# A change to a kernel

A Trainium2 kernel in Tile. Each change is traced through the code before it is run; then its result is given, and at the end why.

## The inputs

From the reference program:

~~~python
kernel_name = 'mk_cond_resid_d1_seqx_r4_8c6c49'
_drawn_inputs = setup_inputs
def setup_inputs(seed: int=0):
    np.random.seed(seed)
    _w = jnp.asarray
    def _rec_inputs():
        import jax
        import jax.numpy as jnp
        _rk = jax.random.key(seed)
        x = -0.0002928 + 1 * jax.random.normal(jax.random.fold_in(_rk, 1), (64, 64, 256), jnp.float32)
        _lenS = 64 - jax.random.randint(jax.random.fold_in(_rk, 7), (64,), 0, max(1, 64 // 4) + 1, jnp.int32)
        _lenS2 = 64 - jax.random.randint(jax.random.fold_in(_rk, 8), (64,), 0, max(1, 64 // 4) + 1, jnp.int32)
        cond_256 = -0.106481 + 1.03144 * jax.random.normal(jax.random.fold_in(_rk, 11), (64, 64), jnp.float32)
        return (x, cond_256)
    x, cond_256 = _rec_inputs()
    def _L0_cond_setup():
        import jax, jax.numpy as jnp
        import numpy as np
        TOP_K = 2
        EPS = 1e-06
        B, S, H, G, E, M = (2, 512, 256, 64, 8, 512)
        key = jax.random.key(seed)
        ks = jax.random.split(key, 16)
        s_h = 1.0 / np.sqrt(H)
        s_g = 1.0 / np.sqrt(G)
        s_m = 1.0 / np.sqrt(M)
        return {'x': jax.random.normal(ks[0], (B, S, H), jnp.float32), 'genre_embed': jax.random.normal(ks[1], (B, 1, G), jnp.float32), 'rms_w': jnp.ones((H,), jnp.float32), 'wg_W': jax.random.normal(ks[2], (H, E), jnp.float32) * s_h, 'wg_b': jnp.zeros((E,), jnp.float32), 'gg_W': jax.random.normal(ks[3], (G, E), jnp.float32) * s_g, 'gg_b': jnp.zeros((E,), jnp.float32), 'W1': jax.random.normal(ks[4], (E, H, M), jnp.float32) * s_h, 'b1': jnp.zeros((E, M), jnp.float32), 'W2': jax.random.normal(ks[5], (E, M, M), jnp.float32) * s_m, 'b2': jnp.zeros((E, M), jnp.float32), 'W3': jax.random.normal(ks[6], (E, M, H), jnp.float32) * s_m, 'b3': jnp.zeros((E, H), jnp.float32)}
    _L0_cond_all = _L0_cond_setup()
    _L0_cond_in = {k: v for k, v in _L0_cond_all.items() if k in ('rms_w', 'wg_W', 'wg_b', 'gg_W', 'gg_b', 'W1', 'b1', 'W2', 'b2', 'W3', 'b3')}
    del _L0_cond_all
    return {'x': x, 'cond_256': cond_256, 'L0_cond_rms_w': _L0_cond_in['rms_w'], 'L0_cond_wg_W': _L0_cond_in['wg_W'], 'L0_cond_wg_b': _L0_cond_in['wg_b'], 'L0_cond_gg_W': _L0_cond_in['gg_W'], 'L0_cond_gg_b': _L0_cond_in['gg_b'], 'L0_cond_W1': _L0_cond_in['W1'], 'L0_cond_b1': _L0_cond_in['b1'], 'L0_cond_W2': _L0_cond_in['W2'], 'L0_cond_b2': _L0_cond_in['b2'], 'L0_cond_W3': _L0_cond_in['W3'], 'L0_cond_b3': _L0_cond_in['b3']}
def setup_inputs(seed=0):
    import zlib
    import numpy as np
    out = dict(_drawn_inputs(seed))
    spreads = {'L0_cond_rms_w': (1.0, 0.2),
     'L0_cond_wg_b': (0.0, 0.1),
     'L0_cond_gg_b': (0.0, 0.1),
     'L0_cond_b1': (0.0, 0.32),
     'L0_cond_b2': (0.0, 0.1),
     'L0_cond_b3': (0.0, 0.1)}
    factors = {}
    for name, (base, spread) in spreads.items():
        noise = np.random.default_rng([zlib.crc32(name.encode()), seed]).standard_normal(out[name].shape)
        drawn = base * np.exp(spread * noise) if base else spread * noise
        out[name] = jnp.asarray(drawn.astype(out[name].dtype))
    for name, factor in factors.items():
        out[name] = (out[name] * factor).astype(out[name].dtype)
    return out
~~~

## The kernel

This version passes the check below. Lines that stand in the diff are not repeated here, as marked.

~~~python
from contextlib import ExitStack
import concourse.bass as bass
import concourse.tile as tile
from concourse import mybir
from concourse.bass import ts
from concourse.masks import make_identity
from concourse._compat import with_exitstack
F32 = mybir.dt.float32
F16 = mybir.dt.float16
I32 = mybir.dt.int32
AF = mybir.ActivationFunctionType
ALU = mybir.AluOpType
AX = mybir.AxisListType
EPS = 1e-6
BIG = 3.0e38
@with_exitstack
def kernel_body(
    ctx: ExitStack,
    tc: tile.TileContext,
    x: bass.AP,
    cond: bass.AP,
    rms_w: bass.AP,
    wg_W: bass.AP,
    wg_b: bass.AP,
    gg_W: bass.AP,
    gg_b: bass.AP,
    W1: bass.AP,
    b1: bass.AP,
    W2: bass.AP,
    b2: bass.AP,
    W3: bass.AP,
    b3: bass.AP,
    out: bass.AP,
):
    nc = tc.nc
    V = nc.vector
    P = 128
    B, S, H = x.shape
    G = cond.shape[1]
    E, _, M = W1.shape
    NT = B * S
    NI = NT // P
    TPB = 4
    NG = NI // TPB
    HC = H // P
    MC = M // P
    REP = P // B
    TOPK = 2
    NA = 8
    GA = NA // TPB
    NB = NI - NA
    BT = 128
    NPAIR = NT * TOPK
    NREST = (NPAIR - TOPK * BT + E * (BT - 1)) // BT
    NSURE = (NPAIR - E * BT) // BT
    GC = 16
    NCH = TOPK * NI // GC
    xrows = x.rearrange("b s h -> (b s) h")
    orows = out.rearrange("b s h -> (b s) h")
    xr = xrows.rearrange("(p i) h -> p i h", p=P)
    our = orows.rearrange("(p i) h -> p i h", p=P)
    cwdA = tc.dram_tile([NT, E], F32, name="cwdA")
    cwdR = tc.dram_tile([NT, E], F32, name="cwdR")
    const = ctx.enter_context(tc.tile_pool(name="const", bufs=1))
    wall = ctx.enter_context(tc.tile_pool(name="wall", bufs=1))
    psum = ctx.enter_context(tc.tile_pool(name="psum", bufs=1, space=bass.MemoryType.PSUM))
    PB = [psum.tile([P, 512], F32, tag=f"pb{k}", name=f"pb{k}") for k in range(8)]
    def buf(pool, shape, name, dt=F32):
        return pool.tile(shape, dt, tag=name, name=name)
    rings = {}
    def ring(pool, shape, tag, bufs, b, dt=F32):
        if tag not in rings:
            rings[tag] = [buf(pool, shape, f"{tag}_{k}", dt) for k in range(bufs)]
        return rings[tag][b % bufs]
    rwT = const.tile([P, HC], F32, name="rwT")
    nc.scalar.dma_start(rwT, rms_w.rearrange("(c p) -> p c", p=P))
    wg_in = const.tile([P, HC, E], F32, name="wg_in")
    nc.scalar.dma_start(wg_in, wg_W.rearrange("(c p) e -> p c e", p=P))
    cond_sb = const.tile([B, G], F32, name="cond_sb")
    nc.scalar.dma_start(cond_sb, cond)
    gg_sb = const.tile([G + 2, E], F32, name="gg_sb")
    nc.scalar.dma_start(gg_sb[0:G, :], gg_W)
# ... lines 83 to 90 stand in the diff
    w3a = wall.tile([P, E, MC, H], F32, name="w3a")
    big = wall.tile([P, NG - GA, TPB, H], F32, name="big")
    bigf = big.rearrange("p j k h -> p (j k h)")
    hid = wall.tile([P, 4, MC, BT], F32, name="hid")
    ident = const.tile([P, P], F32, name="ident")
    make_identity(nc, ident)
    ones = const.tile([P, P], F32, name="ones")
    nc.gpsimd.memset(ones, 1.0)
    rank = const.tile([P, E], F32, name="rank")
    nc.gpsimd.iota(rank, [[-1, E]], base=E, channel_multiplier=0, allow_small_or_imprecise_dtypes=True)
    tri = const.tile([P, P], F32, name="tri")
    nc.gpsimd.affine_select(
        out=tri, in_=ones, pattern=[[1, P]], compare_op=ALU.is_gt, fill=0.0, base=0, channel_multiplier=-1
    )
    seg = const.tile([P, E, NB], F32, name="seg")
    nc.gpsimd.memset(seg, 1.0)
    nc.gpsimd.memset(seg[:, :, 0:1], 0.0)
    segA = const.tile([P, E, NA], F32, name="segA")
    nc.gpsimd.memset(segA, 1.0)
    nc.gpsimd.memset(segA[:, :, 0:1], 0.0)
    iotx = const.tile([P, P, GC], F16, name="iotx")
# ... lines 112 to 117 stand in the diff
    tok16 = const.tile([P, NI], F16, name="tok16")
    idxA = const.tile([P, E], I32, name="idxA")
    idxR = const.tile([P, NREST], I32, name="idxR")
    ebt = const.tile([P, NREST], I32, name="ebt")
    nex = const.tile([P, 1], I32, name="nex")
    vT = const.tile([P, 2, E, MC], F32, name="vT")
# ... lines 124 to 131 stand in the diff
    def t3(name, n):
        return buf(gx, [P, n, E], name)
# ... lines 134 to 350 stand in the diff
        V.tensor_tensor_scan(endb, ones[:, 0:E], nbf, 0.0, ALU.mult, ALU.add)
        V.tensor_scalar(nex, endb[:, E - 1 : E], float(-NSURE), None, ALU.add)
# ... lines 353 to 373 stand in the diff
        lo16, hi16 = t2("lo16", N2, F16), t2("hi16", N2, F16)
        V.tensor_copy(sli, slf)
        V.tensor_scalar(sub, sli, P - 1, None, ALU.bitwise_and)
# ... lines 377 to 427 stand in the diff
    def index(b):
        return idxA[:, b : b + 1] if b < E else idxR[:, b - E : b - E + 1]
    def fetch(dst, src, b):
        nc.gpsimd.indirect_dma_start(
            out=dst,
            out_offset=None,
            in_=src,
            in_offset=bass.IndirectOffsetOnAxis(ap=index(b), axis=0),
            bounds_check=NT - 1,
            oob_is_err=False,
# ... lines 438 to 450 stand in the diff
        tp = PB[4][:, 0 : HC * BT].rearrange("p (c t) -> p c t", c=HC)
        for c in range(HC):
            nc.tensor.transpose(tp[:, c, :], g[:, ts(c, P)], ident)
        xTb = ring(run, [P, HC, BT], "xTb", 2, b)
        V.tensor_copy(xTb, tp)
        xT[b] = xTb
    st1 = bigf[:, 0 : HC * M].rearrange("p (c m) -> p c m", c=HC)
    st3 = bigf[:, HC * M : HC * M + MC * H].rearrange("p (c h) -> p c h", c=MC)
    st2 = bigf[:, HC * M + MC * H :].rearrange("p (s c m) -> p s c m", s=2, c=MC)
    def stage_1(b):
        if b < E:
            ww[b] = [w1a[:, b], vT[:, :, b, :], w2a[:, b], w3a[:, b]]
            return
        loads, (e,) = nc.values_load_multi_w_load_instructions(
            ebt[0:1, b - E : b - E + 1],
            engines=[mybir.EngineType.DVE],
            min_val=0,
            max_val=E - 1,
            skip_runtime_bounds_check_because="a count of E - 1 comparisons",
        )
        for ld in loads:
            tc.keep_in_program_order(ld)
        e = ex[b] = bass.ds(e, 1)
        w1 = st1
        bb = ring(run, [P, 2, MC], "bb", 3, b)
        V.tensor_copy(w1, w1a[:, e].rearrange("p e c m -> p (e c) m"))
        V.tensor_copy(bb.unsqueeze(2), vT[:, :, e])
        ww[b] = [w1, bb, None, None]
    def stage_2(b):
        if b < E:
            return
        w2 = st2[:, b % 2]
        V.tensor_copy(w2, w2a[:, ex[b]].rearrange("p e c m -> p (e c) m"))
        ww[b][2] = w2
    def stage_3(b):
        cg = cgs.pop(b)
        bc = ring(run, [P, H], "bc", 2, b)
        if b < E:
            cw, b3e = cg[:, b : b + 1], b3_sb[:, b, :]
        else:
            e = ex.pop(b)
            w3 = st3
            V.tensor_copy(w3, w3a[:, e].rearrange("p e c m -> p (e c) m"))
            ww[b][3] = w3
            cw = ring(run, [P, 1], "cw", 3, b)
            V.tensor_copy(cw, cg[:, e])
            b3e = b3_sb[:, e].rearrange("p e h -> p (e h)")
        V.tensor_scalar(bc, b3e, cw, None, ALU.mult)
        ww[b] += [cw, bc]
    def layer1(b):
        w1, bb = ww[b][0:2]
        xTb = xT.pop(b)
        h1 = hid[:, b % 2]
        for m in range(MC):
            ph = PB[m][:, 0:BT]
            for c in range(HC):
                nc.tensor.matmul(
                    ph, lhsT=w1[:, c, ts(m, P)], rhs=xTb[:, c, :], start=(c == 0), stop=(c == HC - 1)
                )
            nc.scalar.activation(h1[:, m, :], ph, AF.Relu, bias=bb[:, 0, m : m + 1])
        h1s[b] = h1
    def layer2(b):
        _, bb, w2 = ww[b][0:3]
        h1 = h1s.pop(b)
        h2 = hid[:, 2 + b % 2]
        for n in range(MC):
            ph = PB[n][:, 0:BT]
            for m in range(MC):
                nc.tensor.matmul(
                    ph, lhsT=w2[:, m, ts(n, P)], rhs=h1[:, m, :], start=(m == 0), stop=(m == MC - 1)
                )
            nc.scalar.activation(h2[:, n, :], ph, AF.Relu, bias=bb[:, 1, n : n + 1])
        h2s[b] = h2
    def layer3(b):
        w3, cw, bc = ww.pop(b)[3:6]
        h2 = h2s.pop(b)
        y = ring(run, [P, H], "y", 2, b)
        po = PB[5][:, 0:H]
        for n in range(MC):
            nc.tensor.matmul(po, lhsT=h2[:, n, :], rhs=w3[:, n, :], start=(n == 0), stop=(n == MC - 1))
        V.scalar_tensor_tensor(y, po, cw, bc, ALU.mult, ALU.add)
        add = nc.gpsimd.indirect_dma_start(
            out=orows,
            out_offset=bass.IndirectOffsetOnAxis(ap=index(b), axis=0),
            in_=y,
            in_offset=None,
            bounds_check=NT - 1,
            oob_is_err=False,
# ... lines 539 to 548 stand in the diff
                a.ins.name,
                mybir.DependencyInfo(mybir.DependencyClass.Sync, mybir.DependencyReason.DATA),
# ... lines 551 to 591 stand in the diff
        min_val=0,
# ... lines 593 to 599 stand in the diff
    kept = (ww, xT, h1s, h2s, ex, cgs)
    state = [{k: list(v) if isinstance(v, list) else v for k, v in d.items()} for d in kept]
    done = list(adds)
    for k in tc.Switch(nextra, NREST - NSURE + 1, hint="tail"):
        for d, old in zip(kept, state):
            d.clear()
            d.update({b: list(v) if isinstance(v, list) else v for b, v in old.items()})
        adds[:] = done
        for s in range(CUT, SURE + k + 2):
            step(s, SURE + k)
_INS = [
    "x", "cond_256", "L0_cond_rms_w", "L0_cond_wg_W", "L0_cond_wg_b", "L0_cond_gg_W", "L0_cond_gg_b",
    "L0_cond_W1", "L0_cond_b1", "L0_cond_W2", "L0_cond_b2", "L0_cond_W3", "L0_cond_b3",
]
_OUTS = [((64, 64, 256), "float32")]
def kernel(**inputs):
    import numpy as _np
    import concourse.bacc as _bacc
    import concourse.tile as _tile
    from concourse import mybir as _mybir
    from concourse.bass_utils import run_bass_kernel_spmd as _run
    nc = _bacc.Bacc("TRN2", target_bir_lowering=False, num_devices=1)
    arrays, args = {}, []
    for name in _INS:
        a = _np.ascontiguousarray(inputs[name])
        arrays[f"in_{name}_dram"] = a
        args.append(nc.dram_tensor(f"in_{name}_dram", a.shape, _mybir.dt.from_np(a.dtype), kind="ExternalInput").ap())
    for i, (shape, dtype) in enumerate(_OUTS):
        dt = _mybir.dt.from_np(_np.dtype(dtype))
        args.append(nc.dram_tensor(f"out_{i}_dram", shape, dt, kind="ExternalOutput").ap())
    with _tile.TileContext(nc) as tc:
        kernel_body(tc, *args)
    r = _run(nc, [arrays], core_ids=[0])
    got = tuple(r.results[0][f"out_{i}_dram"] for i in range(len(_OUTS)))
    return got[0]
~~~

## The check

Each version is built for the chip and then run in the instruction-level simulator with its race detector on. The run must end, and the outputs must be finite and agree with the reference within bounds. A version can fail by a data race, a semaphore race, a deadlock, NaN or inf, wrong values, a read of memory that it has not written, or a refusal by the build. The simulator fills memory that was never written with NaN and refuses most reads of bytes that still belong to an earlier tile. Tile gives a tile its slot at its first write; tiles of one tag take their slots in the order in which the code first writes them, while other ready work may be reordered; a deadlock over slots is found when the kernel is built. The race detector takes semaphore waits and drains, with what follows from them, as order. Queue order serves between TensorE's matmuls and transposes, except in the row-tile case below; on another engine it does not order a compute instruction's write after an earlier compute instruction's read, whatever the distance. It also counts as data races, when nothing orders them, two engines on one PSUM bank and 32-partition quadrant, reads included; two matmuls from different row tiles of one tiling mode into one bank and quadrant; and two Pool instructions in which different Q7 cores both read or both write the same 16 partitions, the cores being counted from each operand's start partition. A wait on an engine's compute instruction covers its earlier compute instructions. Most reads of SBUF or PSUM bytes last written under another tensor's name are refused, padding included.

## Change 1, to the kernel above

~~~diff
--- before.py
+++ after.py
@@ -83,8 +83,6 @@
     nc.scalar.dma_start(gg_sb[G : G + 1, :], gg_b.unsqueeze(0))
     nc.scalar.dma_start(gg_sb[G + 1 : G + 2, :], wg_b.unsqueeze(0))
     vecs = const.tile([2 * E * MC, P], F32, name="vecs")
-    nc.scalar.dma_start(vecs[0 : E * MC, :], b1.rearrange("e (c p) -> (e c) p", p=P))
-    nc.scalar.dma_start(vecs[E * MC : 2 * E * MC, :], b2.rearrange("e (c p) -> (e c) p", p=P))
     b3_sb = const.tile([P, E, H], F32, name="b3_sb")
     w1a = wall.tile([P, E, HC, M], F32, name="w1a")
     w2a = wall.tile([P, E, MC, M], F32, name="w2a")
@@ -112,6 +110,10 @@
     nc.gpsimd.iota(iotx, [[1, P], [0, GC]], base=0, channel_multiplier=0, allow_small_or_imprecise_dtypes=True)
     iot = const.tile([P, NREST], F32, name="iot")
     nc.gpsimd.iota(iot, [[1, NREST]], base=0, channel_multiplier=0, allow_small_or_imprecise_dtypes=True)
+    OFFA = NT // 2 - 4
+    assert OFFA % NI >= NA
+    toka = const.tile([P, NA], F32, name="toka")
+    nc.gpsimd.iota(toka, [[1, NA]], base=-OFFA, channel_multiplier=NI, allow_small_or_imprecise_dtypes=True)
     tokc = const.tile([P, NI], F32, name="tokc")
     nc.gpsimd.iota(tokc, [[1, NI]], base=-NT // 2, channel_multiplier=NI, allow_small_or_imprecise_dtypes=True)
     tokv = const.tile([P, NI], F32, name="tokv")
@@ -124,8 +126,6 @@
     xin = [big[:, j % (NG - GA)] for j in range(NG)]
     def load_x(j):
         nc.sync.dma_start(xin[j], xr[:, ts(j, TPB), :])
-    for j in range(NG - GA):
-        load_x(j)
     gx = ctx.enter_context(tc.tile_pool(name="gx", bufs=1))
     def t2(name, n, dt=F32):
         return buf(gx, [P, n], name, dt)
@@ -134,217 +134,252 @@
     def te(name, dt=F32):
         return buf(gx, [P, E], name, dt)
     cw8B = t3("cw8B", NI)
-    nc.gpsimd.memset(cw8B, 0.0)
-    nc.gpsimd.dma_start(cwdA.rearrange("(p i) e -> p i e", p=P)[:, NA:NI, :], cw8B[:, NA:NI, :])
-    warm = te("warm")
-    nc.scalar.activation(warm, ones[:, 0:E], AF.Sqrt)
-    wg_sb = gx.tile([P, HC, 32], F32, name="wg_sb")
-    V.memset(wg_sb, 0.0)
-    for c in range(HC):
-        V.tensor_scalar(wg_sb[:, c, 0:E], wg_in[:, c, :], rwT[:, c : c + 1], None, ALU.mult)
-    V.tensor_scalar(tokv, tokc, 0.0, None, ALU.is_ge)
-    V.tensor_tensor(tokv, tokv, tokc, ALU.add)
-    V.tensor_copy(tok16, tokv)
-    cps = PB[6][0:G, 0:B]
-    nc.tensor.transpose(cps, cond_sb, ident[:B, :B])
-    condT = gx.tile([G + 2, B, REP], F32, name="condT")
-    V.memset(condT[G : G + 2, :, :], 1.0)
-    for r in range(REP):
-        V.tensor_copy(condT[0:G, :, r], cps)
-    gps = PB[6][:, 64 : 64 + E]
-    nc.tensor.matmul(gps, lhsT=condT.rearrange("g b r -> g (b r)"), rhs=gg_sb, start=True, stop=True)
-    ggate = gx.tile([P, E], F32, name="ggate")
-    V.tensor_copy(ggate, gps)
-    ss = gx.tile([P, NI], F32, name="ss")
-    graw = gx.tile([P, NI, E], F32, name="graw")
-    tps = [0]
-    def squares(i):
-        sq = ring(gx, [P, H], "sq", 1, i)
-        nc.scalar.activation(sq, xin[i // TPB][:, i % TPB, :], AF.Square, accum_out=ss[:, i : i + 1])
-    def gates(j0, nq, evacs):
-        gT_ps = PB[3]
-        for q in range(nq):
-            j = j0 + q
-            for c in range(HC):
-                n = tps[0]
-                tps[0] += 1
-                tp = PB[n % 3]
-                for k in range(TPB):
-                    nc.tensor.transpose(tp[:, ts(k, P)], xin[j][:, k, ts(c, P)], ident)
-                xTc = hid[:, n % 2].rearrange("p c t -> p (c t)")
-                if evacs[c] == "V":
-                    V.tensor_copy(xTc, tp)
-                else:
-                    nc.scalar.copy(xTc, tp)
-                nc.tensor.matmul(
-                    gT_ps[32 * q : 32 * q + 32, :],
-                    lhsT=wg_sb[:, c, :],
-                    rhs=xTc,
-                    start=(c == 0),
-                    stop=(c == HC - 1),
-                )
+    warm, ggate = te("warm"), te("ggate")
+    wg_sb = buf(gx, [P, HC, 32], "wg_sb")
+    condT = buf(gx, [G + 2, B, REP], "condT")
+    ss = t2("ss", NI)
+    graw = t3("graw", NI)
+    gTs = buf(gx, [P, TPB * P], "gTs")
+    ohA = buf(gx, [P, P, GC], "hotA", F16)
+    sqs = {"A": buf(gx, [P, H], "sqA", F16), "V": buf(gx, [P, H], "sqV", F16)}
+    TB = [PB[k] for k in (0, 1, 2, 5)]
+    def squares(i, eng):
+        xi = xin[i // TPB][:, i % TPB, :]
+        if eng == "A":
+            nc.scalar.activation(sqs[eng], xi, AF.Square, accum_out=ss[:, i : i + 1])
+        else:
+            V.tensor_tensor_reduce(sqs[eng], xi, xi, 1.0, 0.0, ALU.mult, ALU.add, ss[:, i : i + 1])
+    def turn(j, c, n, eng):
+        tp, xTc = TB[n], hid[:, n].rearrange("p c t -> p (c t)")
+        for k in range(TPB):
+            nc.tensor.transpose(tp[:, ts(k, P)], xin[j][:, k, ts(c, P)], ident)
+        if eng == "V":
+            V.tensor_copy(xTc, tp)
+        else:
+            nc.scalar.copy(xTc, tp)
+    def gates(c, bufs):
+        for q, n in enumerate(bufs):
+            nc.tensor.matmul(
+                PB[3][32 * q : 32 * q + 32, :],
+                lhsT=wg_sb[:, c, :],
+                rhs=hid[:, n].rearrange("p c t -> p (c t)"),
+                start=(c == 0),
+                stop=(c == HC - 1),
+            )
+    def upright(nq):
         R = 32 * nq
-        gT = ring(gx, [P, TPB * P], "gTs", 1, 0)
-        V.tensor_copy(gT[0:R, :], gT_ps[0:R, :])
+        nc.scalar.copy(gTs[0:R, :], PB[3][0:R, :])
         gtp = PB[4][:, 0 : TPB * R].rearrange("p (k r) -> p k r", k=TPB)
         for k in range(TPB):
-            nc.tensor.transpose(gtp[:, k], gT[0:R, ts(k, P)], ident[0:R, 0:R])
-        V.tensor_copy(
-            graw[:, j0 * TPB : (j0 + nq) * TPB, :].rearrange("p (q k) e -> p q k e", q=nq),
-            gtp.rearrange("p k (q e) -> p q k e", q=nq)[:, :, :, 0:E],
-        )
-    def route(i0, i1, z):
-        n = i1 - i0
-        W = n * E
-        def over_e(t):
-            return t.unsqueeze(2).to_broadcast([P, n, E])
-        def over_i(t):
-            return t.unsqueeze(1).to_broadcast([P, n, E])
-        var, root, y, t, rstd = (t2(f"{a}{z}", n) for a in ("var", "root", "y", "t", "rstd"))
-        V.tensor_scalar(var, ss[:, i0:i1], 1.0 / H, EPS, ALU.mult, ALU.add)
-        nc.scalar.activation(root, var, AF.Sqrt)
-        V.reciprocal(y, root)
-        V.tensor_tensor(t, var, y, ALU.mult)
-        V.tensor_tensor(t, t, y, ALU.mult)
-        V.tensor_scalar(t, t, -0.5, 1.5, ALU.mult, ALU.add)
-        V.tensor_tensor(rstd, y, t, ALU.mult)
-        yield 7 * n
-        gate = t3(f"gate{z}", n)
-        V.tensor_tensor(gate, graw[:, i0:i1, :], over_e(rstd), ALU.mult)
-        yield W
-        V.tensor_tensor(gate, gate, over_i(ggate), ALU.add)
-        yield W
-        m1, m2, top = (t2(f"{a}{z}", n) for a in ("m1", "m2", "top"))
-        V.tensor_reduce(m1, gate, AX.X, ALU.max)
-        yield W
-        w = t3(f"w{z}", n)
-        nc.gpsimd.tensor_tensor(w, gate, over_e(m1), ALU.subtract)
-        nc.scalar.activation(w, w, AF.Exp)
-        def pick(g, m, sc):
-            V.tensor_tensor(sc, g, over_e(m), ALU.is_equal)
-            yield W
-            V.tensor_tensor(sc, sc, over_i(rank), ALU.mult)
-            yield W
-            V.tensor_reduce(top, sc, AX.X, ALU.max)
-            yield W
-            V.tensor_tensor(sc, sc, over_e(top), ALU.is_equal)
-            yield W
-        oh1, oh2 = t3(f"oh1{z}", n), t3(f"oh2{z}", n)
-        yield from pick(gate, m1, oh1)
-        left = t3(f"left{z}", n)
-        V.scalar_tensor_tensor(left, oh1, -BIG, gate, ALU.mult, ALU.add)
-        yield W
-        V.tensor_reduce(m2, left, AX.X, ALU.max)
-        yield W
-        yield from pick(left, m2, oh2)
-        mask, inc = buf(gx, [P, E, n], f"mask{z}"), buf(gx, [P, E, n], f"inc{z}")
-        V.tensor_tensor(mask.rearrange("p e i -> p i e"), oh1, oh2, ALU.add)
-        yield W
-        V.tensor_tensor_scan(
-            inc.rearrange("p e i -> p (e i)"),
-            (segA if n == NA else seg).rearrange("p e i -> p (e i)"),
-            mask.rearrange("p e i -> p (e i)"),
-            0.0,
-            ALU.mult,
-            ALU.add,
-        )
-        yield 2 * W
-        cnt = te(f"cnt{z}")
-        V.tensor_copy(cnt, inc[:, :, n - 1])
-        offp = PB[6][:, 128 : 128 + 2 * E].rearrange("p (a e) -> p a e", a=2)
-        nc.tensor.matmul(offp[:, 0, :], lhsT=tri, rhs=cnt, start=True, stop=True)
-        nc.tensor.matmul(offp[:, 1, :], lhsT=ones, rhs=cnt, start=True, stop=True)
-        off = buf(gx, [P, 2, E], f"off{z}")
-        V.tensor_copy(off, offp)
-        yield 100
-        def weights(cwd):
-            den, d2 = t2(f"den{z}", n), t2(f"d2{z}", n)
-            V.tensor_reduce(den, w, AX.X, ALU.add)
-            yield W
+            nc.tensor.transpose(gtp[:, k], gTs[0:R, ts(k, P)], ident[0:R, 0:R])
+        return gtp.rearrange("p k (q e) -> p q k e", q=nq)[:, :, :, 0:E]
+    class Part:
+        def __init__(self, z, i0, i1):
+            self.i0, self.i1, self.n, self.z = i0, i1, i1 - i0, z
+            n = self.n
+            self.t = {a: t2(f"{a}{z}", n) for a in ("var", "root", "y", "t", "rstd", "m1", "m2", "top", "den", "d2")}
+            self.gate, self.w = t3(f"gate{z}", n), t3(f"w{z}", n)
+            self.oh, self.pr = (buf(gx, [P, TOPK, n, E], f"{a}{z}") for a in ("oh", "pr"))
+            self.inc = buf(gx, [P, E, n], f"inc{z}")
+            self.seg = segA if z == "A" else seg
+            self.off = PB[6][:, 128 : 128 + 2 * E].rearrange("p (a e) -> p a e", a=2)
+            self.cw8 = cw8B[:, i0:i1, :] if z == "B" else t3("cw8A", n)
+        def over_e(self, t):
+            return t.unsqueeze(2).to_broadcast([P, self.n, E])
+        def over_i(self, t):
+            return t.unsqueeze(1).to_broadcast([P, self.n, E])
+        def norm(self):
+            var, root, y, t, rstd = (self.t[a] for a in ("var", "root", "y", "t", "rstd"))
+            V.tensor_scalar(var, ss[:, self.i0 : self.i1], 1.0 / H, EPS, ALU.mult, ALU.add)
+            nc.scalar.activation(root, var, AF.Sqrt)
+            V.reciprocal(y, root)
+            V.tensor_tensor(t, var, y, ALU.mult)
+            V.tensor_tensor(t, t, y, ALU.mult)
+            V.tensor_scalar(t, t, -0.5, 1.5, ALU.mult, ALU.add)
+            V.tensor_tensor(rstd, y, t, ALU.mult)
+        def choose(self, raw):
+            m1, m2, top = (self.t[a] for a in ("m1", "m2", "top"))
+            gate, left, rstd = self.gate, self.pr[:, 0], self.t["rstd"]
+            if raw is None:
+                V.tensor_tensor(gate, graw[:, self.i0 : self.i1, :], self.over_e(rstd), ALU.mult)
+            else:
+                q = raw.shape[1]
+                V.tensor_tensor(
+                    gate.rearrange("p (q k) e -> p q k e", q=q),
+                    raw,
+                    self.over_e(rstd).rearrange("p (q k) e -> p q k e", q=q),
+                    ALU.mult,
+                )
+            yield
+            V.tensor_tensor(gate, gate, self.over_i(ggate), ALU.add)
+            yield
+            for k, (g, m) in enumerate(((gate, m1), (left, m2))):
+                sc = self.oh[:, k]
+                V.tensor_reduce(m, g, AX.X, ALU.max)
+                yield
+                if k == 0:
+                    nc.gpsimd.tensor_tensor(self.w, gate, self.over_e(m1), ALU.subtract)
+                V.tensor_tensor(sc, g, self.over_e(m), ALU.is_equal)
+                yield
+                V.tensor_tensor(sc, sc, self.over_i(rank), ALU.mult)
+                yield
+                V.tensor_reduce(top, sc, AX.X, ALU.max)
+                yield
+                V.tensor_tensor(sc, sc, self.over_e(top), ALU.is_equal)
+                yield
+                if k == 0:
+                    V.scalar_tensor_tensor(left, sc, -BIG, gate, ALU.mult, ALU.add)
+                    yield
+        def count(self):
+            mask = self.pr[:, 1].rearrange("p i e -> p (i e)").rearrange("p (e i) -> p e i", e=E)
+            V.tensor_tensor(mask.rearrange("p e i -> p i e"), self.oh[:, 0], self.oh[:, 1], ALU.add)
+            V.tensor_tensor_scan(
+                self.inc.rearrange("p e i -> p (e i)"),
+                self.seg.rearrange("p e i -> p (e i)"),
+                mask.rearrange("p e i -> p (e i)"),
+                0.0,
+                ALU.mult,
+                ALU.add,
+            )
+        def totals(self):
+            cnt = self.inc[:, :, self.n - 1]
+            nc.tensor.matmul(self.off[:, 0, :], lhsT=tri, rhs=cnt, start=True, stop=True)
+            nc.tensor.matmul(self.off[:, 1, :], lhsT=ones, rhs=cnt, start=True, stop=True)
+        def pick(self, dst, vals):
+            V.tensor_tensor(self.pr, vals.unsqueeze(1).to_broadcast([P, TOPK, self.n, E]), self.oh, ALU.mult)
+            with nc.allow_low_precision(reason="one term of the sum is not 0, and ranks are exact"):
+                V.tensor_reduce(dst, self.pr, AX.X, ALU.add)
+        def exps(self):
+            d2 = self.t["d2"]
+            nc.scalar.activation(self.w, self.w, AF.Exp)
+            V.tensor_tensor(d2, self.t["m2"], self.t["m1"], ALU.subtract)
+            nc.scalar.activation(d2, d2, AF.Exp)
+        def weights(self):
+            den, d2 = self.t["den"], self.t["d2"]
+            V.tensor_reduce(den, self.w, AX.X, ALU.add)
             V.reciprocal(den, den)
-            V.tensor_tensor(d2, m2, m1, ALU.subtract)
-            nc.scalar.activation(d2, d2, AF.Exp)
             V.tensor_tensor(d2, d2, den, ALU.mult)
-            yield 3 * n
-            cw8, cwt = cw8B if n == NB else t3("cw8A", n), w
-            c8 = cw8[:, NI - n : NI, :] if n == NB else cw8
-            nc.gpsimd.tensor_tensor(c8, oh1, over_e(den), ALU.mult)
-            nc.gpsimd.tensor_tensor(cwt, oh2, over_e(d2), ALU.mult)
-            nc.gpsimd.tensor_tensor(c8, c8, cwt, ALU.add)
-            routed[z + "cw"] = cw8
-        routed[z] = (oh1, oh2, inc, off, weights, gate, left)
-    routed = {}
-    def extract(dst, slots, oh, tmp):
-        V.tensor_tensor(tmp, slots, oh, ALU.mult)
-        yield oh.shape[1] * E
-        V.tensor_reduce(dst, tmp, AX.X, ALU.add)
-        yield oh.shape[1] * E
-    def tokens(idx, tab, z, n):
-        a, b = t2(f"ia{z}", n), t2(f"ib{z}", n)
-        V.tensor_scalar(a, tab, 0.0, -1.0, ALU.is_gt, ALU.mult)
-        V.scalar_tensor_tensor(a, tab, float(NT // 2), a, ALU.add, ALU.add)
-        V.tensor_scalar(b, tab, 0.0, float(NT), ALU.is_equal, ALU.mult)
-        V.tensor_tensor(idx, a, b, ALU.add)
-    for i in range(NA):
-        squares(i)
-    gates(0, GA, "VV")
-    for j in range(NG - GA, NG):
-        load_x(j)
+        def spread(self, cwd, cw8, i0):
+            nc.gpsimd.tensor_tensor(self.cw8, self.oh[:, 0], self.over_e(self.t["den"]), ALU.mult)
+            nc.gpsimd.tensor_tensor(self.w, self.oh[:, 1], self.over_e(self.t["d2"]), ALU.mult)
+            nc.gpsimd.tensor_tensor(self.cw8, self.cw8, self.w, ALU.add)
+            nc.gpsimd.dma_start(cwd.rearrange("(p i) e -> p i e", p=P)[:, i0 : i0 + cw8.shape[1], :], cw8)
+    pA, pB = Part("A", 0, NA), Part("B", NA, NI)
+    lo16A = t2("lo16A", GC, F16)
+    mvA = buf(gx, [P, GC, E], "mvA", F16)
+    totA = te("totA")
+    sa, sb = t2("sa", NREST), t2("sb", NREST)
     def load_weights(e):
         nc.sync.dma_start(w1a[:, e], W1[e].rearrange("(c p) m -> p c m", p=P))
         nc.sync.dma_start(w2a[:, e], W2[e].rearrange("(c p) n -> p c n", p=P))
         nc.sync.dma_start(w3a[:, e], W3[e].rearrange("(c p) h -> p c h", p=P))
-    load_weights(0)
-    load_weights(1)
-    fillA = nc.sync.dma_start(our[:, 0:NA, :], xr[:, 0:NA, :])
-    load_weights(2)
-    nc.sync.dma_start(b3_sb, b3.unsqueeze(0).to_broadcast([P, E, H]))
-    for e in range(3, E):
-        load_weights(e)
-    fillB = nc.sync.dma_start(our[:, NA:NI, :], xr[:, NA:NI, :])
-    for _ in route(0, NA, "A"):
-        pass
-    oh1A, oh2A, incA, offA, weightsA, slotA, tmpA = routed["A"]
-    V.scalar_tensor_tensor(
-        slotA,
-        incA.rearrange("p e i -> p i e"),
-        -1.0,
-        offA[:, 0, :].unsqueeze(1).to_broadcast([P, NA, E]),
-        ALU.add,
-        ALU.add,
-    )
-    rkA = buf(gx, [P, TOPK, NA], "rkA")
-    lo16A = t2("lo16A", GC, F16)
-    mvA = buf(gx, [P, GC, E], "mvA", F16)
-    for k, oh in enumerate((oh1A, oh2A)):
-        for _ in extract(rkA[:, k, :], slotA, oh, tmpA):
+    fills = []
+    def first_part():
+        nc.scalar.activation(warm, ones[:, 0:E], AF.Sqrt)
+        V.memset(wg_sb, 0.0)
+        V.memset(condT[G : G + 2, :, :], 1.0)
+        nc.gpsimd.memset(cw8B, 0.0)
+        nc.gpsimd.dma_start(cwdA.rearrange("(p i) e -> p i e", p=P)[:, NA:NI, :], cw8B[:, NA:NI, :])
+        for j in range(NG - GA):
+            nc.sync.dma_start(xin[j], xr[:, ts(j, TPB), :])
+        nc.sync.dma_start(vecs[0 : E * MC, :], b1.rearrange("e (c p) -> (e c) p", p=P))
+        nc.sync.dma_start(vecs[E * MC : 2 * E * MC, :], b2.rearrange("e (c p) -> (e c) p", p=P))
+        cps = PB[6][0:G, 0:B]
+        nc.tensor.transpose(cps, cond_sb, ident[:B, :B])
+        for c in range(HC):
+            V.tensor_scalar(wg_sb[:, c, 0:E], wg_in[:, c, :], rwT[:, c : c + 1], None, ALU.mult)
+        for q in range(REP):
+            V.tensor_copy(condT[0:G, :, q], cps)
+        turn(0, 0, 0, "V")
+        turn(0, 1, 1, "A")
+        gps = PB[6][:, 64 : 64 + E]
+        nc.tensor.matmul(gps, lhsT=condT.rearrange("g b r -> g (b r)"), rhs=gg_sb, start=True, stop=True)
+        for i in range(TPB):
+            squares(i, "VVAA"[i])
+        turn(1, 0, 2, "V")
+        turn(1, 1, 3, "A")
+        for i in range(TPB):
+            squares(TPB + i, "VVAA"[i])
+        V.tensor_copy(ggate, gps)
+        gates(0, (0, 2))
+        gates(1, (1, 3))
+        pA.norm()
+        raw = upright(GA)
+        for j in range(NG - GA, NG):
+            nc.sync.dma_start(xin[j], xr[:, ts(j, TPB), :])
+        load_weights(0)
+        load_weights(1)
+        fills.append(nc.sync.dma_start(our[:, 0:NA, :], xr[:, 0:NA, :]))
+        load_weights(2)
+        nc.sync.dma_start(b3_sb, b3.unsqueeze(0).to_broadcast([P, E, H]))
+        for e in range(3, E):
+            load_weights(e)
+        fills.append(nc.sync.dma_start(our[:, NA:NI, :], xr[:, NA:NI, :]))
+        for q in range(4):
+            turn(GA + q, 0, q, "A")
+        gates(0, range(4))
+        for _ in pA.choose(raw):
             pass
-    V.tensor_copy(lo16A, rkA.rearrange("p k i -> p (k i)"))
-    ohA = hid[:, 2:4].rearrange("p a c t -> p (a c t)").bitcast(F16).rearrange("p (r g) -> p r g", g=GC)
-    V.tensor_tensor(ohA, iotx, lo16A.unsqueeze(1).to_broadcast([P, P, GC]), ALU.is_equal)
-    for k, oh in enumerate((oh1A, oh2A)):
-        V.tensor_tensor(mvA[:, ts(k, NA), :], oh, tokv[:, 0:NA].unsqueeze(2).to_broadcast([P, NA, E]), ALU.mult)
-    tabA = PB[7][:, 0:E]
-    for g in range(GC):
-        nc.tensor.matmul(tabA, lhsT=ohA[:, :, g], rhs=mvA[:, g, :], start=(g == 0), stop=(g == GC - 1))
-    tokens(idxA, tabA, "A", E)
-    for _ in weightsA(cwdA):
-        pass
-    nc.gpsimd.dma_start(cwdA.rearrange("(p i) e -> p i e", p=P)[:, 0:NA, :], routed["Acw"])
-    vps = PB[6][:, 256 : 256 + 2 * E * MC]
-    nc.tensor.transpose(vps, vecs, ident[: 2 * E * MC, : 2 * E * MC])
-    V.tensor_copy(vT.rearrange("p l e c -> p (l e c)"), vps)
-    gates(GA, 4, "AA")
-    for i in range(NA, NI):
-        squares(i)
-    gates(GA + 4, NG - GA - 4, "AA")
+        pA.count()
+        for q in range(2):
+            turn(GA + q, 1, q, "A")
+        pA.totals()
+        slot = pA.gate
+        V.scalar_tensor_tensor(
+            slot, pA.inc.rearrange("p e i -> p i e"), -1.0, pA.over_i(pA.off[:, 0, :]), ALU.add, ALU.add
+        )
+        pA.pick(lo16A.rearrange("p (k i) -> p k i", k=TOPK), slot)
+        V.tensor_tensor(ohA, iotx, lo16A.unsqueeze(1).to_broadcast([P, P, GC]), ALU.is_equal)
+        V.tensor_tensor(
+            mvA.rearrange("p (k i) e -> p k i e", k=TOPK),
+            pA.oh,
+            toka.unsqueeze(1).unsqueeze(3).to_broadcast([P, TOPK, NA, E]),
+            ALU.mult,
+        )
+        V.tensor_copy(totA, pA.off[:, 1, :])
+        for q in range(2, 4):
+            turn(GA + q, 1, q, "A")
+        gates(1, range(4))
+        raw = upright(4)
+        nc.scalar.copy(graw[:, NA : NA + 4 * TPB, :].rearrange("p (q k) e -> p q k e", q=4), raw)
+        tabA = PB[7][:, 0:E]
+        for g in range(GC):
+            nc.tensor.matmul(tabA, lhsT=ohA[:, :, g], rhs=mvA[:, g, :], start=(g == 0), stop=(g == GC - 1))
+        V.tensor_scalar(sa[:, 0:E], tabA, 0.0, float(NT), ALU.is_equal, ALU.mult)
+        V.scalar_tensor_tensor(idxA, tabA, float(OFFA), sa[:, 0:E], ALU.add, ALU.add)
+    def second_part():
+        j0 = GA + 4
+        for c in range(HC):
+            for q in range(2):
+                turn(j0 + q, c, 2 * c + q, "A")
+        for c in range(HC):
+            gates(c, (2 * c, 2 * c + 1))
+        raw = upright(2)
+        nc.scalar.copy(graw[:, j0 * TPB : NI, :].rearrange("p (q k) e -> p q k e", q=2), raw)
+        vps = PB[6][:, 256 : 256 + 2 * E * MC]
+        nc.tensor.transpose(vps, vecs, ident[: 2 * E * MC, : 2 * E * MC])
+        pA.exps()
+        V.tensor_copy(vT.rearrange("p l e c -> p (l e c)"), vps)
+        pA.weights()
+        pA.spread(cwdA, pA.cw8, 0)
+    mms = []
+    def table():
+        for lo, hi, g in mms:
+            nc.tensor.matmul(PB[7][:, 0:NREST], lhsT=lo, rhs=hi, start=(g == 0), stop=(g == TOPK * NI - 1))
+        mms.clear()
     def rest():
-        yield from route(NA, NI, "B")
-        oh1B, oh2B, incB, offB, weightsB, slotB, tmpB = routed["B"]
+        pB.norm()
+        yield 1500
+        for _ in pB.choose(None):
+            yield 420
+        pB.count()
+        yield 1100
+        yield None
+        pB.totals()
         more, mm, nbf, endb, base, offs = (te(a) for a in ("more", "mm", "nbf", "endb", "base", "offs"))
         nb_i = te("nb_i", I32)
-        V.tensor_scalar(more, offA[:, 1, :], float(-BT), 0.0, ALU.add, ALU.max)
-        V.tensor_tensor(mm, more, offB[:, 1, :], ALU.add)
+        V.tensor_scalar(more, totA, float(-BT), 0.0, ALU.add, ALU.max)
+        V.tensor_tensor(mm, more, pB.off[:, 1, :], ALU.add)
         V.tensor_scalar(nb_i, mm, float(BT - 1), None, ALU.add)
         V.tensor_scalar(nb_i, nb_i, BT.bit_length() - 1, None, ALU.arith_shift_right)
         V.tensor_copy(nbf, nb_i)
@@ -353,21 +388,20 @@
         V.tensor_tensor(base, endb, nbf, ALU.subtract)
         V.tensor_scalar(base, base, float(BT), None, ALU.mult)
         V.tensor_tensor(offs, base, more, ALU.add)
-        V.scalar_tensor_tensor(offs, offB[:, 0, :], -1.0, offs, ALU.add, ALU.add)
-        yield 700
-        V.tensor_tensor(
-            slotB, incB.rearrange("p e i -> p i e"), offs.unsqueeze(1).to_broadcast([P, NB, E]), ALU.add
-        )
-        yield NB * E
-        sl = buf(gx, [P, TOPK, NI], "sl")
-        low = t2("low", NA)
-        for k, (ohA_, ohB_) in enumerate(((oh1A, oh1B), (oh2A, oh2B))):
-            yield from extract(sl[:, k, NA:NI], slotB, ohB_, tmpB)
-            yield from extract(sl[:, k, 0:NA], base.unsqueeze(1).to_broadcast([P, NA, E]), ohA_, tmpA)
-            V.scalar_tensor_tensor(sl[:, k, 0:NA], rkA[:, k, :], float(-BT), sl[:, k, 0:NA], ALU.add, ALU.add)
-            V.tensor_scalar(low, rkA[:, k, :], float(BT), float(-4 * NPAIR), ALU.is_lt, ALU.mult)
-            V.tensor_tensor(sl[:, k, 0:NA], sl[:, k, 0:NA], low, ALU.add)
-            yield 300
+        V.scalar_tensor_tensor(offs, pB.off[:, 0, :], -1.0, offs, ALU.add, ALU.add)
+        yield 2200
+        slot = pB.gate
+        V.tensor_tensor(slot, pB.inc.rearrange("p e i -> p i e"), pB.over_i(offs), ALU.add)
+        yield 500
+        sl, rk, low = (buf(gx, [P, TOPK, m], a) for a, m in (("sl", NI), ("rk", NA), ("low", NA)))
+        pB.pick(sl[:, :, NA:NI], slot)
+        yield 1200
+        pA.pick(sl[:, :, 0:NA], pA.over_i(base))
+        V.tensor_copy(rk, lo16A.rearrange("p (k i) -> p k i", k=TOPK))
+        V.scalar_tensor_tensor(sl[:, :, 0:NA], rk, float(-BT), sl[:, :, 0:NA], ALU.add, ALU.add)
+        V.tensor_scalar(low, rk, float(BT), float(-4 * NPAIR), ALU.is_lt, ALU.mult)
+        V.tensor_tensor(sl[:, :, 0:NA], sl[:, :, 0:NA], low, ALU.add)
+        yield 1200
         slf = sl.rearrange("p k i -> p (k i)")
         N2 = TOPK * NI
         sli, sub = t2("sli", N2, I32), t2("sub", N2, I32)
@@ -377,51 +411,55 @@
         V.tensor_copy(lo16, sub)
         V.tensor_scalar(sli, sli, P.bit_length() - 1, None, ALU.arith_shift_right)
         V.tensor_copy(hi16, sli)
-        yield 500
-        tab = PB[7][:, 0:NREST]
-        LW, HW = P * GC // 2, NREST * GC // 2
-        for c in range(NCH):
-            cols = slice(c * GC, (c + 1) * GC)
-            b0 = (c % 2) * (LW + HW)
-            ohl = bigf[:, b0 : b0 + LW].bitcast(F16).rearrange("p (r g) -> p r g", g=GC)
-            ohh = bigf[:, b0 + LW : b0 + LW + HW].bitcast(F16).rearrange("p (t g) -> p t g", g=GC)
-            V.tensor_tensor(ohl, iotx, lo16[:, cols].unsqueeze(1).to_broadcast([P, P, GC]), ALU.is_equal)
-            yield P * GC // 2
-            V.tensor_tensor(
-                ohh, iotx[:, 0:NREST, :], hi16[:, cols].unsqueeze(1).to_broadcast([P, NREST, GC]), ALU.is_equal
-            )
-            yield NREST * GC // 2
-            i0 = c * GC % NI
-            V.tensor_tensor(
-                ohh, ohh, tok16[:, i0 : i0 + GC].unsqueeze(1).to_broadcast([P, NREST, GC]), ALU.mult
-            )
-            for g in range(GC):
-                nc.tensor.matmul(
-                    tab,
-                    lhsT=ohl[:, :, g],
-                    rhs=ohh[:, :, g],
-                    start=(c == 0 and g == 0),
-                    stop=(c == NCH - 1 and g == GC - 1),
-                )
-            yield NREST * GC // 2
-        tokens(idxR, tab, "R", NREST)
-        yield 600
+        yield 1000
+        pB.exps()
+        yield 200
+        pB.weights()
+        yield 800
+        nc.gpsimd.tensor_copy(cw8B[:, 0:NA, :], pA.cw8)
+        pB.spread(cwdR, cw8B, 0)
         ebf = t2("ebf", NREST)
-        ebc = rings["gTs"][0][:, 0 : NREST * (E - 1)].rearrange("p (t e) -> p t e", e=E - 1)
+        ebc = gTs[:, 0 : NREST * (E - 1)].rearrange("p (t e) -> p t e", e=E - 1)
         V.tensor_tensor(
             ebc,
             iot.unsqueeze(2).to_broadcast([P, NREST, E - 1]),
             endb[:, 0 : E - 1].unsqueeze(1).to_broadcast([P, NREST, E - 1]),
             ALU.is_ge,
         )
-        yield 600
+        yield 750
         V.tensor_reduce(ebf, ebc, AX.X, ALU.add)
         V.tensor_copy(ebt, ebf)
-        yield 700
-        yield from weightsB(cwdR)
-        cw8 = routed["Bcw"]
-        nc.gpsimd.tensor_copy(cw8[:, 0:NA, :], routed["Acw"])
-        nc.gpsimd.dma_start(cwdR.rearrange("(p i) e -> p i e", p=P), cw8)
+        yield 950
+        tab = PB[7][:, 0:NREST]
+        LW, HW = P * GC // 2, NREST * GC // 2
+        for c in range(NCH):
+            cols = slice(c * GC, (c + 1) * GC)
+            b0 = (c % 2) * (LW + 2 * HW)
+            ohl = bigf[:, b0 : b0 + LW].bitcast(F16).rearrange("p (r g) -> p r g", g=GC)
+            ohh = bigf[:, b0 + LW : b0 + LW + HW].bitcast(F16).rearrange("p (t g) -> p t g", g=GC)
+            ohv = bigf[:, b0 + LW + HW : b0 + LW + 2 * HW].bitcast(F16).rearrange("p (g t) -> p g t", g=GC)
+            V.tensor_tensor(ohl, iotx, lo16[:, cols].unsqueeze(1).to_broadcast([P, P, GC]), ALU.is_equal)
+            yield 1250
+            V.tensor_tensor(
+                ohh, iotx[:, 0:NREST, :], hi16[:, cols].unsqueeze(1).to_broadcast([P, NREST, GC]), ALU.is_equal
+            )
+            yield 750
+            i0 = c * GC % NI
+            V.tensor_tensor(
+                ohv.rearrange("p g t -> p t g"),
+                ohh,
+                tok16[:, i0 : i0 + GC].unsqueeze(1).to_broadcast([P, NREST, GC]),
+                ALU.mult,
+            )
+            for g in range(GC):
+                mms.append((ohl[:, :, g], ohv[:, g, :], c * GC + g))
+            yield 1300
+        yield None
+        V.tensor_scalar(sa, tab, 0.0, -1.0, ALU.is_gt, ALU.mult)
+        V.scalar_tensor_tensor(sa, tab, float(NT // 2), sa, ALU.add, ALU.add)
+        V.tensor_scalar(sb, tab, 0.0, float(NT), ALU.is_equal, ALU.mult)
+        V.tensor_tensor(idxR, sa, sb, ALU.add)
+        yield 800
     run = ctx.enter_context(tc.tile_pool(name="run", bufs=1))
     ww, xT, h1s, h2s, ex, cgs = {}, {}, {}, {}, {}, {}
     adds = []
@@ -438,13 +476,9 @@
         )
     def gather(b):
         g = ring(run, [P, H], "xg", 3, b)
-        if b < 3:
-            nc.gpsimd.memset(g, 0.0)
         fetch(g, xrows, b)
     def gather_cw(b):
         cg = cgs[b] = ring(run, [P, E], "cg", 3, b)
-        if b < 3:
-            nc.gpsimd.memset(cg, 0.0)
         fetch(cg, (cwdA if b < E else cwdR)[:, :], b)
     def transpose_x(b):
         g = rings["xg"][b % 3]
@@ -539,10 +573,10 @@
             compute_op=ALU.add,
         )
         if b < E:
-            tc.declare_no_dep(add.ins, fillB.ins, reason="the first E tiles hold tokens of the first part alone")
-        behind = [adds[-1]] if adds else [fillA]
+            tc.declare_no_dep(add.ins, fills[1].ins, reason="the first E tiles hold tokens of the first part alone")
+        behind = [adds[-1]] if adds else [fills[0]]
         if b == E:
-            behind.append(fillB)
+            behind.append(fills[1])
         for a in behind:
             tc.add_manual_dep(
                 add.ins,
@@ -551,41 +585,63 @@
                 reason="a token's row is read and written back",
             )
         adds.append(add)
-    def step(s, last):
-        if s + 2 < last:
+    def step(s, last, more=None):
+        late = s + 2 == E
+        if s + 2 < last and not late:
             gather(s + 2)
         if s < last:
             gather_cw(s)
-        if s < last:
             layer1(s)
         if s + 1 < last:
             transpose_x(s + 1)
             stage_1(s + 1)
+        if s == last:
+            layer3(s - 2)
+            stage_3(s - 1)
         if 1 <= s <= last:
             layer2(s - 1)
+        if more is not None:
+            more()
         if s + 1 < last:
             stage_2(s + 1)
-        if s >= 2:
+        if s >= 2 and s != last:
             layer3(s - 2)
-        if 1 <= s <= last:
+        if 1 <= s < last:
             stage_3(s - 1)
-    gather(0)
-    stage_1(0)
-    gather(1)
-    transpose_x(0)
-    other = rest()
+        if late:
+            gather(s + 2)
     SURE = E + NSURE
     CUT = SURE - 2
-    for s in range(E - 2):
-        step(s, SURE)
-        spent = 0
-        while spent < 4500:
-            cost = next(other, None)
-            if cost is None:
-                break
-            spent += cost + 80
-    for _ in other:
-        pass
+    for k in range(3):
+        nc.gpsimd.memset(ring(run, [P, H], "xg", 3, k), 0.0)
+        nc.gpsimd.memset(ring(run, [P, E], "cg", 3, k), 0.0)
+    V.tensor_scalar(tokv, tokc, 0.0, None, ALU.is_ge)
+    V.tensor_tensor(tokv, tokv, tokc, ALU.add)
+    V.tensor_copy(tok16, tokv)
+    with tc.manual_schedule():
+        first_part()
+        gather(0)
+        gather(1)
+        second_part()
+        stage_1(0)
+        transpose_x(0)
+        for i in range(NA, NI):
+            squares(i, "AV"[i % 2])
+        other = rest()
+        def routing(ns):
+            while ns > 0:
+                c = next(other, None)
+                if c is None:
+                    break
+                ns -= c
+        def finish():
+            for c in other:
+                if c is None:
+                    table()
+        routing(2000)
+        for s in range(E - 1):
+            table()
+            step(s, SURE, more=lambda: routing(4600) if s < E - 2 else finish())
     ENGS = (mybir.EngineType.PE, mybir.EngineType.DVE, mybir.EngineType.Activation, mybir.EngineType.Pool)
     nextra = nc.values_load(
         nex[0:1, 0:1],
@@ -593,7 +649,7 @@
         max_val=NREST - NSURE,
         skip_runtime_bounds_check_because="the tiles behind the first E are NSURE to NREST",
     )
-    for s in range(E - 2, CUT):
+    for s in range(E - 1, CUT):
         if s == CUT - 1:
             tc.switch_hint({e: nextra for e in ENGS}, NREST - NSURE + 1, "tail")
         step(s, SURE)
~~~

### Trace

1. Hunks in order.
   - `vecs` DMAs leave the ACT queue for sync.
   - `toka` [P,8] is new, with `OFFA` = 2044.
   - The early x loads move.
   - Generator `route` becomes class `Part`. `gates` and `squares` are split. `hotA`, `sqA`, `sqV`, `sa`, `sb`, `totA` and `rk` are new. `TB` uses banks 0, 1, 2, 5.
   - `first_part` and `second_part` run under `tc.manual_schedule()`.
   - Table matmuls are deferred through `mms`, with `ohv` added to `bigf`.
   - xg/cg memsets are hoisted.
   - Fill dependencies go through `fills`.
   - `step` gains `more`, `late` and an early `layer3` at `s == last`. The main loop is split at E-1.

2. Constants: NT=4096, NI=32, NA=8, NB=24, NG=8, GA=2, NREST=8952//128=69, NSURE=56, SURE=64, NCH=4.

3. `toka`: values run from -2044 to 32*127+7-2044=2027, exact in F16. Could a real token give 0 and be taken as empty? That needs 32p+i=2044, so i=28, and i<8; `assert OFFA % NI >= NA` closes it. An empty cell becomes 2044+4096=6140, beyond `bounds_check=NT - 1`.

4. Gate accumulation, first trip. `turn(0,0,0)`, `turn(0,1,1)`, `turn(1,0,2)` and `turn(1,1,3)` fill hid 0..3. `gates(0,(0,2))` starts quadrants 0 and 1 of PB[3]; `gates(1,(1,3))` adds to them. Do starts in one bank clear a neighbour's bits? The Trainium skill's PSUM page puts the zero region at bank × written quadrant, and each q owns 32 partitions. For x tiles 2..5 `gates(0, range(4))` is traced before `turn(GA+q, 1, q)` overwrites hid, and nothing else goes into PB[3] before `gates(1, range(4))`. For 6 and 7, `2*c+q` matches `gates(c,(2*c,2*c+1))`.

5. `raw` is a live view of PB[4]. Is it overwritten before `pA.choose(raw)` reads it? The next writer is `upright(4)`, traced after choose. Its operands are PSUM raw and SBUF rstd, one PSUM input. The view is [P,2,4,8], so `raw.shape[1]`=2 fits n=8. `graw` 0:8 is never written, and only `graw[:, NA:NI]` is read.

6. `big` slots: tiles 6 and 7 reuse slots 0 and 1. Squares 0..7 and both turns that read them precede the second loads in the text. Squares 8..31 come before any table chunk writes `bigf`.

7. PSUM sharing: pA.off and pB.off are the same columns of PB[6]. Is pA's total lost? `V.tensor_copy(totA, pA.off[:, 1, :])` and the slot instruction precede `pB.totals()`; later code reads `totA`. Each off matmul is a complete group, so start clearing bits hurts none.

8. Part reuse. `left`=pr[:,0] dies after the second is_equal, and `mask`=pr[:,1] after the scan, before `pick` writes all of pr. `slot`=gate is overwritten after Pool reads gate for w; that is a tracked hazard. `pick` reduces to F16 `lo16A`; ranks are below 1024, exact, and the reduction sits inside `allow_low_precision`. `rk` copies it back unchanged. `exps` and `weights` precede `spread`, so `den` and `d2` are ready.

9. Deferred matmuls: could chunk c+2 overwrite `ohl`/`ohv` before chunk c's matmuls are traced? That would give wrong values, so the costs are run by hand.
   - `routing(2000)`: 1500, 420, 420. choose has 13 yields in all.
   - s=0: eleven 420s, ending at -20.
   - s=1: 1100, then None breaks.
   - s=2: 2200, 500, 1200, 1200.
   - s=3: 1000, 200, 800, 750, 950, 1250 (chunk 0 ohl).
   - s=4: 750, 1300, 1250, 750, 1300: chunks 0 and 1 are queued.
   - s=5: `table()` emits 0 and 1 first; then chunk 2 in full and chunk 3's ohl and ohh.
   - s=6: `table()` emits chunk 2; `finish()` queues chunk 3, meets None, calls `table()`, then computes idxR.

   Each buffer's matmuls are traced before its reuse. g runs 0..63 in order, with start at 0 and stop at 63. The suspicion fails on the counts.

10. `bigf` room: LW=1024, HW=552, two blocks of 2128 = 4256 of 6144 floats. `ohv` is written through its transposed view in full before being read.

11. Indices: gather(8) needs idxR. At s=6 `late` is true, so `gather(s + 2)` comes after `more()`, which is finish. gather(9) is at s=7, after it. `ebt` and cwdR are written before `stage_1(8)` at s=7 and `gather_cw(8)` at s=8.

12. `step` tail: at s == last, `layer3(s-2)` reads h2 from the previous step and st3 before `stage_3(s-1)` overwrites st3. `layer2(s-1)` takes `ww[b][0:3]`, still present. At last+1 `layer3(last-1)` runs; `range(CUT, SURE+k+2)` reaches it.

13. Weight tables: cw8B zero goes to cwdA rows NA:NI; pA.cw8 goes to 0:NA before `gather_cw(0)`. cw8B's first 8 columns are copied before `pB.spread(cwdR, cw8B, 0)`.

14. Squares on V: out F16, accumulator into fp32 `ss`, all in SBUF. The argument order of `tensor_tensor_reduce` is not settled by a printed line; its eight operands read plausibly.

15. Space, in bytes per partition at 32-byte rounding.
    - wall: 32768+65536+32768+24576+8192=163840.
    - const: b3 8192, iotx 4096, others about 5024, so 17312.
    - gx: shared 10176 (hotA 4096, gTs 2048, and so on), Part A 2368, Part B 6336, small 896, rest 1664, so 21440.
    - run: 9504.

    The sum is 212096. The SBUF page gives about 208 KiB usable, 212992. It fits by roughly 900 bytes.

16. Order: could the manual order close a cycle? Every dependency points back in the text, and all tags have their own single tile, so no slot is awaited. The Pool queue's gathers wait for idxA, whose producers need only earlier Pool work (`w`). `fills` is filled before any `layer3`. The xg/cg memsets precede the fetches, so skipped rows hold finite data.

17. Weighing: no fault was found on the printed path. The remaining risks are the narrow space margin and the builder's treatment of `manual_schedule`. The riskiest new access is the delayed read of `ohl`/`ohv`, closed by `table()` at the head of each s and by the None in `finish`. The forecast is a pass.

Verdict before the run: it passes the check (chance of passing: 77 in 100).

### Result

The version passed the check.

## Why change 1 passed

A near version deadlocked:

~~~text
DeadlockException: Deadlock detected!
Tile ohA_136 (needed by I-343, InstTensorTensor from kernel.py::332) is waiting for a slot of tag 'ohA' (without tag= or offset=, a tile's tag is its name) of pool 'gx' (bufs=1); all of that tag's slots are held by ohA_151.
If the tiles on a line above must be live at the same time, raise bufs= for their tag or give some of them another tag.
  line 686, in kernel: with _tile.TileContext(nc) as tc:
~~~

From that version to this one:

~~~diff
--- before.py
+++ after.py
@@ -141,5 +141,5 @@
     graw = t3("graw", NI)
     gTs = buf(gx, [P, TPB * P], "gTs")
-    ohA = buf(gx, [P, P, GC], "ohA", F16)
+    ohA = buf(gx, [P, P, GC], "hotA", F16)
     sqs = {"A": buf(gx, [P, H], "sqA", F16), "V": buf(gx, [P, H], "sqV", F16)}
     TB = [PB[k] for k in (0, 1, 2, 5)]
~~~

The near version broke on a tag name. `buf` passes `tag=name`, so in pool `gx` (`bufs=1`) two tiles with one name share one slot. `Part` builds names with `f"{a}{z}"`. For `pA`, a is "oh" and z is "A", so the tag is `ohA`. The separate F16 one-hot table is the Python variable `ohA`, but its tag is "hotA", and that string keeps the two apart.

The near version named the table "ohA". Its message says `ohA_136`, needed by I-343 (InstTensorTensor), waits for tag 'ohA', whose slot `ohA_151` holds. Likely I-343 is `V.tensor_tensor(ohA, iotx, ...)` and `ohA_151` is `pA.oh`. By then `choose` has written `pA.oh`. It must stay live for the `mvA` product, for `pA.spread` and for `pA.pick(sl[:, :, 0:NA], pA.over_i(base))` in `rest`. Under `tc.manual_schedule()` VectorE keeps the written order, and its reads of `pA.oh` for the `mvA` product and for that `pick` stand later in it, so the slot cannot be freed for the table that comes before them.

The deciding rule, that a tag's tiles share `bufs` slots, comes from the message and from `buf`. The differing line changes only the string. In the kernel before the change the table was a view of `hid` and the one-hots were tagged `oh1A` and `oh2A`, so these could not collide.

On a chip. No chip run of this version is shown, and a pass in the simulator leaves that open.

The trace in hindsight. Step 16 decided it: "all tags have their own single tile, so no slot is awaited". That is true, and it is the very property the near version broke, but the step lists no names. The pair "hotA" and `f"{a}{z}"` giving `ohA` was never compared; steps 1 and 15 only mention `hotA`. So the outcome was right and the nearest failure was closed by assertion.



Step 14 left the argument order of `tensor_tensor_reduce` as a guess; the pass settles that it is accepted with right values. The pass also settles the space doubt of step 15 (212096 against about 212,800, about 700 bytes spare) and the `manual_schedule` doubt of step 17, for the build and the simulator.

To carry over. When a change adds tiles whose tag is their name and some names are assembled by a format string, expand every string and compare it with the literal names in the same `bufs=1` pool. Two equal names share one slot, whatever their Python variables are called.
